# A change to a kernel

A Trainium2 kernel in Tile for eight cores. Each change is traced through the code before it is run; then its result is given, and at the end why.

## The inputs

From the reference program:

~~~python
kernel_name = 'mk_xattn_ffn_d1_seqx_r8_46d9ff'
~~~

The reference program's inputs, by name, type and shape, before any split over the cores:

~~~text
x: bfloat16 [64, 64, 128]
ctx_2048: bfloat16 [64, 64, 256]
mask_BxS2_fk1: bfloat16 [64, 64]
L0_xattn_W_src: bfloat16 [256, 256]
L0_xattn_b_src: bfloat16 [256]
L0_xattn_W_tgt: bfloat16 [128, 128]
L0_xattn_b_tgt: bfloat16 [128]
L0_xattn_W_out: bfloat16 [128, 256]
L0_xattn_b_out: bfloat16 [128]
L0_ffn_w_gate: bfloat16 [352, 128]
L0_ffn_w_up: bfloat16 [352, 128]
L0_ffn_w_down: bfloat16 [128, 352]
~~~

## The kernel

This version passes the check below.

~~~python
import ml_dtypes
import numpy as np
import concourse.bass as bass
import concourse.tile as tile
from concourse import mybir
from concourse.libnrt import (
    TRN2_NUM_CORES_PER_NODE,
    PhysicalAddress,
    get_dma_mask_from_physical,
    logical_to_physical_core_id,
)
F32 = mybir.dt.float32
F16 = mybir.dt.float16
BF16 = mybir.dt.bfloat16
BF16_NP = ml_dtypes.bfloat16
ALU = mybir.AluOpType
ACTF = mybir.ActivationFunctionType
X = mybir.AxisListType.X
NEG = -1.0e30
MMIN = 1.0 + 2.0 ** -7
MFAC = 2.0 ** 22 * (1.0 - 2.0 ** -8)
TIE = 1.0 - 2.0 ** -22
NCH = 2
CH = [(0, 128), (128, 128), (256, 96)]
def input_shard_spec():
    c8 = ("core_a", "core_b", "hbm")
    return {
        "x": (c8, None, None),
        "ctx_2048": (c8, None, None),
        "mask_BxS2_fk1": (c8, None),
        "L0_ffn_w_gate": (c8, None),
        "L0_ffn_w_up": (c8, None),
        "L0_ffn_w_down": (c8, None),
    }
def _consts():
    p = np.arange(128)
    ident = np.eye(128, dtype=np.float32)
    hm = np.repeat((p[:, None] // 16 == np.arange(8)[None, :]).astype(np.float32), 64, axis=1)
    sel = np.zeros((128, 4, 2, 64), np.float32)
    for g in range(4):
        for par in range(2):
            sel[2 * g + par, g, par, :] = 1.0
    mt = np.zeros((128, 4, 2, 64), np.float32)
    for b in range(8):
        mt[32 + b, b // 2, b % 2, :] = 1.0
    return np.concatenate([ident, hm, sel.reshape(128, 512), mt.reshape(128, 512)], 1).astype(BF16_NP)
def kernel(tc, ins, outs):
    nc = tc.nc
    x, ctx, mask = ins["x"], ins["ctx_2048"], ins["mask_BxS2_fk1"]
    out = outs[0]
    const_d = nc.inline_tensor(_consts())
    V, S, G, T = nc.vector, nc.scalar, nc.gpsimd, nc.tensor
    with tc.sbuf_pool(name="sb", bufs=1) as sb, tc.psum_pool(name="p0", bufs=3) as p0, tc.psum_pool(
        name="p1", bufs=3
    ) as p1, tc.psum_pool(name="px", bufs=2) as px:
        S.preload_act_table_set("natural_log_exp_and_others")
        x_sb = sb.tile([128, NCH, 2, 128], BF16, name="x_sb")
        ctx_sb = sb.tile([128, NCH, 2, 256], BF16, name="ctx_sb")
        idb_t = sb.tile([128, 128], BF16, name="idb")
        hm_t = sb.tile([128, 512], BF16, name="hm")
        c2 = sb.tile([128, 1024], BF16, name="c2")
        idb = idb_t[:]
        hm = hm_t[:].rearrange("p (h s) -> p h s", h=8)
        selm = c2[:, 0:512].rearrange("p (h s) -> p h s", h=8)
        mT = c2[:, 512:1024].rearrange("p (a b) -> p a b", a=4)
        wsrc = sb.tile([128, 2, 256], BF16, name="wsrc")
        wtgt = sb.tile([128, 128], BF16, name="wtgt")
        wout = sb.tile([128, 256], BF16, name="wout")
        wal = sb.tile([128, 352], BF16, name="wal")
        mbc = sb.tile([128, 512], BF16, name="mbc")
        mrow = sb.tile([64, 64], BF16, name="mrow")
        bc3 = sb.tile([128, 3], BF16, name="bc3")
        bo_r = sb.tile([1, 128], BF16, name="bo_r")
        V.memset(wal[:].bitcast(F32), 0.0)
        nc.sync.dma_start(
            x_sb[:].rearrange("p c i d -> p c (i d)"),
            x[:, :, :].flatten_outer_dims().rearrange("(c p i) d -> p c (i d)", c=NCH, i=2),
        )
        nc.sync.dma_start(idb, const_d[:, 0:128])
        nc.sync.dma_start(
            ctx_sb[:].rearrange("p c i d -> p c (i d)"),
            ctx[:, :, :].flatten_outer_dims().rearrange("(c p i) d -> p c (i d)", c=NCH, i=2),
        )
        nc.sync.dma_start(wsrc[:], ins["L0_xattn_W_src"][:, :].rearrange("(o p) f -> p o f", p=128))
        nc.sync.dma_start(wtgt[:], ins["L0_xattn_W_tgt"][:, :])
        nc.sync.dma_start(bc3[:, 0:2], ins["L0_xattn_b_src"][:].rearrange("(k p) -> p k", k=2))
        nc.sync.dma_start(bc3[:, 2:3], ins["L0_xattn_b_tgt"][:].rearrange("(p o) -> p o", o=1))
        nc.sync.dma_start(hm_t[:], const_d[:, 128:640])
        nc.sync.dma_start(c2[:], const_d[:, 640:1664])
        nc.sync.dma_start(mrow[32:40, :], mask[:, :])
        nc.sync.dma_start(mbc[:], mask[:, :].flatten().partition_broadcast(128))
        G.dma_start(wal[0:44, 0:128], ins["L0_ffn_w_gate"][:, :])
        G.dma_start(wal[44:88, 0:128], ins["L0_ffn_w_up"][:, :])
        G.dma_start(wal[96:112, :], ins["L0_ffn_w_down"][:, :])
        nc.sync.dma_start(wout[:], ins["L0_xattn_W_out"][:, :])
        nc.sync.dma_start(bo_r[:], ins["L0_xattn_b_out"][:].rearrange("(o p) -> o p", o=1))
        every = sb.tile([128, NCH, 8, 256], BF16, name="every")
        wall = sb.tile([128, 8, 136], F16, name="wall")
        wsend = sb.tile([128, 136], F16, name="wsend")
        vst_all = sb.tile([128, 8, 4, 34], F16, name="vst")
        hq_all = sb.tile([128, NCH, 2, 384], BF16, name="hq_all")
        eps = sb.tile([128, 1], F32, name="eps")
        mh = sb.tile([128, 2], F32, name="mh")
        ph = sb.tile([128, 2], F32, name="ph")
        ones_b = sb.tile([1, 128], BF16, name="ones_b")
        zeros = sb.tile([128, 512], BF16, name="zeros")
        V.memset(zeros[:].bitcast(F32), 0.0)
        V.memset(eps[:], 1e-5)
        V.memset(mh[:], -0.5)
        V.memset(ph[:], 0.5)
        V.memset(ones_b[:], 1.0)
        V.memset(vst_all[:].rearrange("p a b c -> p (a b c)").bitcast(F32), 0.0)
        V.memset(vst_all[0:64, :, :, 32:33], 1.0)
        V.memset(vst_all[64:128, :, :, 33:34], 1.0)
        V.memset(wsend[:, 120:136], 0.0)
        V.memset(hq_all[:, :, :, 352:384], 0.0)
        G.memset(every[:].rearrange("p a b c -> p (a b c)").bitcast(F32), 0.0)
        idf = sb.tile([128, 128], F32, name="idf")
        id16 = sb.tile([128, 128], F16, name="id16")
        xn = sb.tile([128, NCH, 2, 128], F32, name="xn")
        def ln1_stats(c):
            st = sb.tile([128, 2, 6], F32, name=f"st1{c}")
            mv = sb.tile([128, 2, 2], F32, name=f"mv1{c}")
            for i in range(2):
                V.bn_stats(st[:, i, :], x_sb[:, c, i, :])
            for i in range(2):
                V.bn_aggr(mv[:, i, :], st[:, i, :])
            return mv
        def ln1_rstd(c, mv):
            rs = sb.tile([128, 2], F32, name=f"rs1{c}")
            S.activation(rs[:], mv[:, :, 1], ACTF.Ln, bias=eps[:])
            S.activation(rs[:], rs[:], ACTF.Exp, scale=-0.5)
            return rs
        def ln1_norm(c, mv, rs):
            nb = sb.tile([128, 2], F32, name=f"nb1{c}")
            V.scalar_tensor_tensor(nb[:], mv[:, :, 0], -1.0, rs[:], ALU.mult, ALU.mult)
            for i in range(2):
                if c == 0:
                    V.tensor_scalar(
                        xn[:, c, i, :], x_sb[:, c, i, :], rs[:, i : i + 1], nb[:, i : i + 1], ALU.mult, ALU.add
                    )
                else:
                    S.activation(
                        xn[:, c, i, :], x_sb[:, c, i, :], ACTF.Identity, bias=nb[:, i : i + 1], scale=rs[:, i : i + 1]
                    )
        def quant_steps(src, out_ap, nblk, tag, parts=128, norm=None, fin=None, pre=None):
            n = nblk * 16
            am = sb.tile([128, nblk], F32, name=f"am_{tag}")
            sc = sb.tile([128, nblk], F32, name=f"sc_{tag}")
            inv = sb.tile([128, nblk], F32, name=f"inv_{tag}")
            a = sb.tile([128, n], F32, name=f"a_{tag}")
            m = sb.tile([128, n], F32, name=f"m_{tag}")
            P = slice(0, parts)
            blk = lambda t: t.rearrange("p (b k) -> p b k", k=16)
            bc = lambda t: t.unsqueeze(2).broadcast_to([parts, nblk, 16])
            V.tensor_reduce(am[P], blk(src), X, ALU.max, apply_absolute_value=True)
            if norm is None:
                V.tensor_scalar(inv[P], am[P], 1.0 / 6.0 / TIE, 1e-12 / TIE, ALU.mult, ALU.max)
                V.reciprocal(inv[P], inv[P])
                (pre or V).tensor_tensor(blk(a[P]), blk(src), bc(inv[P]), ALU.mult)
                G.tensor_scalar(sc[P], am[P], 1.0 / 6.0, 1e-12, ALU.mult, ALU.max)
            else:
                sd, rs = norm
                hb = nblk // 2
                for i in range(2):
                    H = slice(hb * i, hb * i + hb)
                    V.tensor_scalar(inv[P, H], am[P, H], 1e12 / 6.0, sd[:, i : i + 1], ALU.mult, ALU.max)
                V.reciprocal(inv[P], inv[P])
                V.scalar_tensor_tensor(blk(a[P]), blk(src), 1e12 * TIE, bc(inv[P]), ALU.mult, ALU.mult)
                half = lambda t: t.rearrange("p (i b) -> p i b", i=2)
                G.tensor_tensor(
                    half(sc[P]), half(am[P]), rs.unsqueeze(2).broadcast_to([parts, 2, hb]), ALU.mult
                )
                G.tensor_scalar(sc[P], sc[P], 1.0 / 6.0, 1e-12, ALU.mult, ALU.max)
            yield
            S.activation(m[P], a[P], ACTF.Abs, scale=MFAC)
            yield
            V.scalar_tensor_tensor(a[P], m[P], MMIN * MFAC, a[P], ALU.max, ALU.add)
            V.scalar_tensor_tensor(a[P], m[P], MMIN * MFAC, a[P], ALU.max, ALU.subtract, reverse1=True)
            (fin or V).tensor_tensor(blk(out_ap), blk(a[P]), bc(sc[P]), ALU.mult)
            yield
        wsT = sb.tile([128, 2, 256], BF16, name="wsT")
        wtT = sb.tile([128, 128], F32, name="wtT")
        bcol = sb.tile([128, 3], F32, name="bcol")
        ps_of = [lambda shape, dt, name: p0.tile(shape, dt, name=name, tag="w0"),
                 lambda shape, dt, name: p1.tile(shape, dt, name=name, tag="w1")]
        def ctx_T(c):
            pct = ps_of[c]([128, 2, 2, 128], BF16, "pct")
            for k in range(2):
                for i in range(2):
                    T.transpose(pct[:, k, i, :], ctx_sb[:, c, i, 128 * k : 128 * k + 128], idb)
            ctxT = sb.tile([128, 2, 256], BF16, name=f"ctxT{c}")
            for k in range(2):
                S.copy(ctxT[:, k].rearrange("d (p i) -> d i p", i=2), pct[:, k])
            return ctxT
        def x_T(c):
            pxn = ps_of[c]([128, 2, 128], F32, "pxn")
            for i in range(2):
                T.transpose(pxn[:, i, :], xn[:, c, i, :], idf[:])
            xnT = sb.tile([128, 256], F32, name=f"xnT{c}")
            S.copy(xnT[:].rearrange("d (p i) -> d i p", i=2), pxn[:])
            return xnT
        def keys(c, ctxT):
            pk = ps_of[c]([128, 256], F32, "pk")
            for k in range(2):
                T.matmul(pk[:], wsT[:, k, 0:128], ctxT[:, k, :], start=(k == 0), stop=(k == 1))
            kf = sb.tile([128, 256], F16, name=f"kf{c}")
            S.activation(kf[:], pk[:], ACTF.Identity, bias=bcol[:, 0:1])
            return kf
        def key_pads(pr, kf, kp, e=V):
            e.tensor_tensor(
                kp[:, 2 * pr : 2 * pr + 2],
                kf[:, 128 * pr : 128 * pr + 128]
                .rearrange("p (b s) -> p b s", b=2)
                .unsqueeze(2)
                .broadcast_to([128, 2, 8, 64]),
                hm.unsqueeze(1).broadcast_to([128, 2, 8, 64]),
                ALU.mult,
            )
        def queries(c, xnT):
            pq = ps_of[c]([128, 256], F32, "pq")
            T.matmul(pq[:], wtT[:], xnT[:], start=True, stop=True)
            qf = sb.tile([128, 256], F16, name=f"qf{c}")
            mk = mbc[:, 256 * c : 256 * c + 256]
            V.scalar_tensor_tensor(qf[:], pq[:], bcol[:, 2:3], mk, ALU.add, ALU.mult)
            return qf
        def values(c, ctxT):
            pv = ps_of[c]([128, 4, 4, 16], F32, "pv")
            for b in range(4):
                for r in range(2):
                    for k in range(2):
                        T.matmul(
                            pv[64 * r : 64 * r + 64, b],
                            ctxT[:, k, 64 * b : 64 * b + 64],
                            wsT[:, k, 128:256].rearrange("p (g r d) -> p g r d", r=2, d=16)[:, :, r, :],
                            start=(k == 0),
                            stop=(k == 1),
                            tile_position=(0, 64 * r),
                        )
            vst = vst_all[:, 4 * c : 4 * c + 4]
            S.copy(vst[0:64, :, :, 0:16], pv[0:64])
            S.copy(vst[64:128, :, :, 16:32], pv[64:128])
            return vst
        x1s = [px.tile([128, 2, 128], F32, name=f"x1{c}", tag="x1") for c in range(NCH)]
        def mask_scores(c, pr):
            ps = ps_of[c]([128, 512], F32, "ps")
            T.matmul(ps[:], mT[:, 2 * c + pr], selm.rearrange("p h s -> p (h s)"), start=True, stop=False)
            return ps
        def row_scores(c, pr, ps, qf, kp, negm):
            for bb in range(2):
                b = 2 * pr + bb
                T.matmul(
                    ps[64 * bb : 64 * bb + 64, :],
                    qf[:, 64 * b : 64 * b + 64],
                    kp[:, b].rearrange("p h s -> p (h s)"),
                    start=False,
                    stop=True,
                    tile_position=(0, 64 * bb),
                )
            V.tensor_reduce(negm[:, pr, :], ps[:].rearrange("p (h s) -> p h s", h=8), X, ALU.max, negate=True)
        def max_rows(c, pr, negm):
            pmx = ps_of[c]([8, 128], BF16, "pmx")
            T.transpose(pmx[:], negm[:, pr, :], idb)
            (V.tensor_copy if c == 0 else S.copy)(mT[0:8, 2 * c + pr, :], pmx[:])
        def probs(c, pr, qf, kp, pT):
            st = ps_of[c]([128, 4, 128], F32, "st")
            for g in range(4):
                T.matmul(
                    st[:, g, :],
                    selm[:, 2 * g : 2 * g + 2, :].rearrange("p h s -> p (h s)"),
                    mT[:, 2 * c + pr, :],
                    start=True,
                    stop=False,
                )
                for bb in range(2):
                    b = 2 * pr + bb
                    T.matmul(
                        st[:, g, 64 * bb : 64 * bb + 64],
                        kp[:, b, 2 * g : 2 * g + 2, :].rearrange("p h s -> p (h s)"),
                        qf[:, 64 * b : 64 * b + 64],
                        start=False,
                        stop=(bb == 1),
                    )
            S.activation(pT[:, pr], st[:], ACTF.Exp)
        def weighted(pr, po, pT, vst):
            for bb in range(2):
                for g in range(4):
                    T.matmul(
                        po[64 * bb : 64 * bb + 64, 4 * pr + g, :],
                        pT[:, pr, g, 64 * bb : 64 * bb + 64],
                        vst[:, 2 * pr + bb, g, :],
                        start=True,
                        stop=True,
                        tile_position=(0, 64 * bb),
                    )
        def divide(c, po):
            rd = sb.tile([128, 8, 2], F32, name=f"rd{c}")
            V.reciprocal(rd[:], po[:, :, 32:34])
            on = sb.tile([128, 8, 2, 16], F32, name=f"on{c}")
            V.tensor_tensor(
                on[:],
                po[:, :, 0:32].rearrange("p a (r d) -> p a r d", r=2),
                rd[:].unsqueeze(3).broadcast_to([128, 8, 2, 16]),
                ALU.mult,
            )
            return on
        def o_T(c, on):
            pot = ps_of[c]([128, 2, 128], F32, "pot")
            for pr in range(2):
                T.transpose(pot[:, pr, :], on[:, 4 * pr : 4 * pr + 4].rearrange("p a r d -> p (a r d)"), idf[:])
            oT = sb.tile([128, 256], F32, name=f"oT{c}")
            S.copy(oT[:], pot[:].rearrange("p a b -> p (a b)"))
            return oT
        def project_out(c, src, half):
            sv = src[:].rearrange("d (p i) -> d i p", i=2)
            for i in range(2):
                T.matmul(x1s[c][:, i, :], sv[:, i], woT[:, half, :], start=False, stop=True, skip_group_check=True)
        def residual(c):
            T.matmul(x1s[c][:], idb, x_sb[:, c], start=True, stop=True)
            for part in boe2:
                T.matmul(
                    x1s[c][:], ones_b[:], part[:].unsqueeze(1).broadcast_to([1, 2, 128]),
                    start=False, stop=True, skip_group_check=True,
                )
        woT = sb.tile([128, 2, 128], F32, name="woT")
        boe = sb.tile([1, 128], F32, name="boe")
        boe2 = [sb.tile([1, 128], BF16, name=f"boe{k}") for k in "hl"]
        bor_f = sb.tile([1, 128], F32, name="bor_f")
        wq = sb.tile([128, 352], F16, name="wq")
        wquant = quant_steps(wal[:], wq[:], 22, "w", fin=G, pre=G)
        negm = [sb.tile([128, 2, 8], BF16, name=f"negm{c}") for c in range(NCH)]
        pT = [sb.tile([128, 2, 4, 128], F16, name=f"pT{c}") for c in range(NCH)]
        kp = [sb.tile([128, 4, 8, 64], F16, name=f"kp{c}") for c in range(NCH)]
        def norm2(c):
            x1c = x1s[c]
            st = sb.tile([128, 2, 6], F32, name=f"st2{c}")
            mv = sb.tile([128, 2, 2], F32, name=f"mv2{c}")
            sd = sb.tile([128, 2], F32, name=f"sd2{c}")
            rs = sb.tile([128, 2], F32, name=f"rs2{c}")
            nm = sb.tile([128, 2], F32, name=f"nm2{c}")
            ve = sb.tile([128, 2], F32, name=f"ve2{c}")
            for i in range(2):
                V.bn_stats(st[:, i, :], x1c[:, i, :])
            for i in range(2):
                V.bn_aggr(mv[:, i, :], st[:, i, :])
            if c:
                V.tensor_scalar(nm[:], mv[:, :, 0], -1.0, None, ALU.mult)
            G.tensor_scalar(ve[:], mv[:, :, 1], 1e-5, None, ALU.add)
            G.tensor_tensor(sd[:], ve[:], ph[:], ALU.pow)
            G.tensor_tensor(rs[:], ve[:], mh[:], ALU.pow)
            xc = sb.tile([128, 2, 128], F32, name=f"xc{c}")
            for i in range(2):
                if c == 0:
                    V.tensor_scalar(xc[:, i, :], x1c[:, i, :], mv[:, i, 0:1], None, ALU.subtract)
                else:
                    S.activation(xc[:, i, :], x1c[:, i, :], ACTF.Identity, bias=nm[:, i : i + 1])
            return xc, sd, rs
        xq = [sb.tile([128, 256], F16, name=f"xq{c}") for c in range(NCH)]
        def xq_steps(c, xc, sd, rs):
            return quant_steps(xc[:].rearrange("p i f -> p (i f)"), xq[c][:], 16, f"x{c}", norm=(sd[:], rs[:]))
        def xq_T(c):
            pxq = ps_of[c]([128, 256], F16, "pxq")
            for i in range(2):
                T.transpose(pxq[:, 128 * i : 128 * i + 128], xq[c][:, 128 * i : 128 * i + 128], id16[:])
            xqT = sb.tile([128, 256], F16, name=f"xqT{c}")
            S.copy(xqT[:], pxq[:])
            return xqT
        def gate_up(c, i, xqT):
            pg = ps_of[c]([128, 8, 44], F32, "pg")
            pu = ps_of[c]([128, 8, 44], F32, "pu")
            T.matmul(pg[:], xqT[:, 128 * i : 128 * i + 128], wall[:, :, 0:44], start=True, stop=True)
            T.matmul(pu[:], xqT[:, 128 * i : 128 * i + 128], wall[:, :, 44:88], start=True, stop=True)
            h = sb.tile([128, 352], F32, name=f"h{c}{i}")
            S.activation(h[:], pg[:].rearrange("p a b -> p (a b)"), ACTF.Silu)
            return h, pu
        def h_steps(c, i, h, pu, fin):
            V.tensor_tensor(h[:], h[:], pu[:].rearrange("p a b -> p (a b)"), ALU.mult)
            return quant_steps(h[:], hq_all[:, c, i, 0:352], 22, f"h{c}{i}", fin=fin, pre=G if c == 0 else V)
        ob = [sb.tile([128, 2, 128], BF16, name=f"ob{c}") for c in range(NCH)]
        def down(c, i):
            pht = ps_of[c]([128, 3, 128], BF16, "pht")
            for k in range(3):
                T.transpose(pht[:, k, :], hq_all[:, c, i, 128 * k : 128 * k + 128], idb)
            hT = sb.tile([128, 3, 128], BF16, name=f"hT{c}{i}")
            S.copy(hT[:], pht[:])
            for k in range(3):
                T.matmul(
                    x1s[c][:, i, :],
                    hT[:, k, :],
                    wall[:, :, 88 + 16 * k : 104 + 16 * k],
                    start=False,
                    stop=True,
                    skip_group_check=True,
                )
            S.copy(ob[c][:, i], x1s[c][:, i])
        ET = mybir.EngineType
        order = {ET.DVE, ET.Activation, ET.PE}
        with tc.manual_schedule(engines=order):
            wu = ps_of[0]([128, 512], F32, "wu")
            for _ in range(7):
                T.matmul(wu[:], zeros[:, 0:128], zeros[:], start=True, stop=True)
            def keep_clock(c, n):
                wu = ps_of[c]([128, 512], F32, "wu")
                for _ in range(n):
                    T.matmul(wu[:], zeros[:, 0:128], zeros[:], start=True, stop=True)
            mv0 = ln1_stats(0)
            rs0 = ln1_rstd(0, mv0)
            V.tensor_copy(idf[:], idb)
            G.tensor_copy(id16[:], idb)
            mv1 = ln1_stats(1)
            rs1 = ln1_rstd(1, mv1)
            ln1_norm(0, mv0, rs0)
            ctxT0 = ctx_T(0)
            pw = p1.tile([128, 5, 128], BF16, name="pw", tag="w1")
            for o in range(2):
                for k in range(2):
                    T.transpose(pw[:, 2 * k + o, :], wsrc[:, o, 128 * k : 128 * k + 128], idb)
            T.transpose(pw[:, 4, :], wtgt[:], idb)
            V.tensor_copy(wsT[:].rearrange("p k o -> p (k o)"), pw[:, 0:4, :].rearrange("p a b -> p (a b)"))
            V.tensor_scalar(wtT[:], pw[:, 4, :], 0.25, None, ALU.mult)
            xnT0 = x_T(0)
            V.tensor_copy(bcol[:, 0:2], bc3[:, 0:2])
            V.tensor_scalar(bcol[:, 2:3], bc3[:, 2:3], 0.25, None, ALU.mult)
            kf0 = keys(0, ctxT0)
            ln1_norm(1, mv1, rs1)
            V.tensor_scalar(
                selm[32:40], mrow[32:40].unsqueeze(1).broadcast_to([8, 8, 64]), 0.0, NEG, ALU.is_equal, ALU.mult
            )
            key_pads(0, kf0, kp[0])
            qf0 = queries(0, xnT0)
            key_pads(1, kf0, kp[0])
            vst0 = values(0, ctxT0)
            pwo = ps_of[1]([128, 2, 128], BF16, "pwo")
            T.transpose(pwo[:, 0, :], wout[:, 0:128], idb)
            T.transpose(pwo[:, 1, :], wout[:, 128:256], idb)
            S.copy(woT[:], pwo[:])
            ps00 = mask_scores(0, 0)
            ps01 = mask_scores(0, 1)
            row_scores(0, 0, ps00, qf0, kp[0], negm[0])
            row_scores(0, 1, ps01, qf0, kp[0], negm[0])
            G.tensor_copy(bor_f[:], bo_r[:])
            pbo = ps_of[1]([1, 128], F32, "pbo")
            T.matmul(pbo[:], bcol[:, 1:2], woT[:, 1, :], start=True, stop=True)
            ctxT1 = ctx_T(1)
            max_rows(0, 0, negm[0])
            xnT1 = x_T(1)
            max_rows(0, 1, negm[0])
            V.tensor_tensor(boe[:], pbo[:], bor_f[:], ALU.add)
            G.tensor_copy(boe2[0][:], boe[:])
            G.tensor_tensor(boe2[1][:], boe[:], boe2[0][:], ALU.subtract)
            next(wquant)
            probs(0, 0, qf0, kp[0], pT[0])
            kf1 = keys(1, ctxT1)
            probs(0, 1, qf0, kp[0], pT[0])
            next(wquant)
            key_pads(0, kf1, kp[1])
            key_pads(1, kf1, kp[1], G)
            po0 = ps_of[0]([128, 8, 34], F32, "po")
            weighted(0, po0, pT[0], vst0)
            qf1 = queries(1, xnT1)
            weighted(1, po0, pT[0], vst0)
            on0 = divide(0, po0)
            ps10 = mask_scores(1, 0)
            vst1 = values(1, ctxT1)
            row_scores(1, 0, ps10, qf1, kp[1], negm[1])
            oT0 = o_T(0, on0)
            residual(0)
            project_out(0, xnT0, 0)
            next(wquant)
            ps11 = mask_scores(1, 1)
            row_scores(1, 1, ps11, qf1, kp[1], negm[1])
            project_out(0, oT0, 1)
            max_rows(1, 0, negm[1])
            max_rows(1, 1, negm[1])
            pwq = ps_of[0]([128, 136], F16, "pwq")
            T.transpose(pwq[:, 0:88], wq[0:88, 0:128], id16[0:88, 0:88])
            for k, (o, n) in enumerate(CH):
                T.transpose(pwq[0:n, 88 + 16 * k : 104 + 16 * k], wq[96:112, o : o + n], id16[96:112, 96:112])
            S.copy(wsend[:, 0:120], pwq[:, 0:120])
            S.copy(wsend[0:96, 120:136], pwq[0:96, 120:136])
        with tc.collective(
            replica_groups=[list(range(8))], shared_outs=[wall[:], every[:]], sems=1 + NCH
        ) as cc:
            inc = cc.remote_dma_broadcast_einops(
                wall[:], wsend[:], remote_sem=cc.sems[0], repeat="R p f -> S p R f"
            )
            cc.wait_inc(cc.sems[0], inc, acquire=[wall[:]])
            def send(c, ob):
                obf = ob[:].rearrange("p i d -> p (i d)")
                node = TRN2_NUM_CORES_PER_NODE
                for arm in tc.SwitchCoreId([mybir.EngineType.Pool]):
                    rank = arm.logical % 8
                    lg = arm.logical % node
                    phys = lambda l: logical_to_physical_core_id(l, arm.node_id_4 & 1, trn_type="TRN2")
                    root = phys(lg - rank)
                    if rank:
                        pa = PhysicalAddress.from_phys(root)
                        mk = get_dma_mask_from_physical(phys(lg), root)
                        cc.remote_dma(
                            every[:, c, rank, :],
                            obf,
                            remote_sem=cc.sems[1 + c],
                            pid=pa.pnc,
                            routing_id=pa.rid,
                            dma_engine_mask=mk,
                        )
                    else:
                        n = sum(bin(get_dma_mask_from_physical(phys(lg + r), root)).count("1") for r in range(1, 8))
                        cc.wait_inc(cc.sems[1 + c], n, acquire=[every[:]])
            def store(c, ob):
                ovw = out[:, :, :].flatten_outer_dims().rearrange("(r c p i) d -> c p r (i d)", r=8, c=NCH, i=2)
                nc.sync.dma_start(ovw[c][:, 1:8], every[:, c, 1:8, :])
                nc.scalar.dma_start(ovw[c][:, 0], ob[:].rearrange("p i d -> p (i d)"))
            with tc.manual_schedule(engines={ET.Activation, ET.PE}):
                n0 = norm2(0)
                probs(1, 0, qf1, kp[1], pT[1])
                probs(1, 1, qf1, kp[1], pT[1])
                S.preload_act_table_set("silu_and_others")
                q0 = xq_steps(0, *n0)
                next(q0), next(q0)
                residual(1)
                project_out(1, xnT1, 0)
                po1 = ps_of[1]([128, 8, 34], F32, "po")
                weighted(0, po1, pT[1], vst1)
                weighted(1, po1, pT[1], vst1)
                on1 = divide(1, po1)
                keep_clock(0, 4)
                next(q0)
                oT1 = o_T(1, on1)
                keep_clock(0, 2)
                project_out(1, oT1, 1)
                xqT0 = xq_T(0)
                n1 = norm2(1)
                g00 = gate_up(0, 0, xqT0)
                g01 = gate_up(0, 1, xqT0)
                q1 = xq_steps(1, *n1)
                next(q1), next(q1)
                h00 = h_steps(0, 0, *g00, G)
                next(h00), next(h00)
                next(q1)
                xqT1 = xq_T(1)
                g10 = gate_up(1, 0, xqT1)
                h01 = h_steps(0, 1, *g01, G)
                next(h01), next(h01)
                g11 = gate_up(1, 1, xqT1)
                next(h00)
                keep_clock(0, 4)
                down(0, 0)
                h10 = h_steps(1, 0, *g10, G)
                next(h10), next(h10)
                next(h01)
                h11 = h_steps(1, 1, *g11, V)
                next(h11), next(h11)
                keep_clock(0, 4)
                down(0, 1)
                keep_clock(0, 6)
                next(h10)
                next(h11)
                down(1, 0)
                down(1, 1)
            for c in range(NCH):
                send(c, ob[c])
                store(c, ob[c])
~~~

## The check

Each version is built for the chip and then run in the instruction-level simulator with its race detector on. The run must end, and the outputs must be finite and agree with the reference within bounds. A version can fail by a data race, a semaphore race, a deadlock, NaN or inf, wrong values, a read of memory that it has not written, or a refusal by the build. The simulator fills memory that was never written with NaN and refuses most reads of bytes that still belong to an earlier tile. Tile gives a tile its slot at its first write; tiles of one tag take their slots in the order in which the code first writes them, while other ready work may be reordered; a deadlock over slots is found when the kernel is built.

## Change 1, to the kernel above

~~~diff
--- before.py
+++ after.py
@@ -153,7 +153,15 @@
             P = slice(0, parts)
             blk = lambda t: t.rearrange("p (b k) -> p b k", k=16)
             bc = lambda t: t.unsqueeze(2).broadcast_to([parts, nblk, 16])
-            V.tensor_reduce(am[P], blk(src), X, ALU.max, apply_absolute_value=True)
+            if pre is not None and parts == 128 and tag[0] == "h":
+                t = sb.tile([128, nblk, 8], F32, name=f"t_{tag}")
+                lo = blk(src)
+                G.tensor_tensor(t[:], lo[:, :, 0:8], lo[:, :, 8:16], ALU.abs_max)
+                G.tensor_tensor(t[:, :, 0:4], t[:, :, 0:4], t[:, :, 4:8], ALU.max)
+                G.tensor_tensor(t[:, :, 0:2], t[:, :, 0:2], t[:, :, 2:4], ALU.max)
+                G.tensor_tensor(am[P], t[:, :, 0], t[:, :, 1], ALU.max)
+            else:
+                V.tensor_reduce(am[P], blk(src), X, ALU.max, apply_absolute_value=True)
             if norm is None:
                 V.tensor_scalar(inv[P], am[P], 1.0 / 6.0 / TIE, 1e-12 / TIE, ALU.mult, ALU.max)
                 V.reciprocal(inv[P], inv[P])
@@ -337,23 +345,17 @@
             mv = sb.tile([128, 2, 2], F32, name=f"mv2{c}")
             sd = sb.tile([128, 2], F32, name=f"sd2{c}")
             rs = sb.tile([128, 2], F32, name=f"rs2{c}")
-            nm = sb.tile([128, 2], F32, name=f"nm2{c}")
             ve = sb.tile([128, 2], F32, name=f"ve2{c}")
             for i in range(2):
                 V.bn_stats(st[:, i, :], x1c[:, i, :])
             for i in range(2):
                 V.bn_aggr(mv[:, i, :], st[:, i, :])
-            if c:
-                V.tensor_scalar(nm[:], mv[:, :, 0], -1.0, None, ALU.mult)
             G.tensor_scalar(ve[:], mv[:, :, 1], 1e-5, None, ALU.add)
             G.tensor_tensor(sd[:], ve[:], ph[:], ALU.pow)
             G.tensor_tensor(rs[:], ve[:], mh[:], ALU.pow)
             xc = sb.tile([128, 2, 128], F32, name=f"xc{c}")
             for i in range(2):
-                if c == 0:
-                    V.tensor_scalar(xc[:, i, :], x1c[:, i, :], mv[:, i, 0:1], None, ALU.subtract)
-                else:
-                    S.activation(xc[:, i, :], x1c[:, i, :], ACTF.Identity, bias=nm[:, i : i + 1])
+                V.tensor_scalar(xc[:, i, :], x1c[:, i, :], mv[:, i, 0:1], None, ALU.subtract)
             return xc, sd, rs
         xq = [sb.tile([128, 256], F16, name=f"xq{c}") for c in range(NCH)]
         def xq_steps(c, xc, sd, rs):
@@ -375,7 +377,7 @@
             return h, pu
         def h_steps(c, i, h, pu, fin):
             V.tensor_tensor(h[:], h[:], pu[:].rearrange("p a b -> p (a b)"), ALU.mult)
-            return quant_steps(h[:], hq_all[:, c, i, 0:352], 22, f"h{c}{i}", fin=fin, pre=G if c == 0 else V)
+            return quant_steps(h[:], hq_all[:, c, i, 0:352], 22, f"h{c}{i}", fin=fin, pre=G if c == 0 else None)
         ob = [sb.tile([128, 2, 128], BF16, name=f"ob{c}") for c in range(NCH)]
         def down(c, i):
             pht = ps_of[c]([128, 3, 128], BF16, "pht")
@@ -472,6 +474,7 @@
             project_out(0, oT0, 1)
             max_rows(1, 0, negm[1])
             max_rows(1, 1, negm[1])
+            n0 = norm2(0)
             pwq = ps_of[0]([128, 136], F16, "pwq")
             T.transpose(pwq[:, 0:88], wq[0:88, 0:128], id16[0:88, 0:88])
             for k, (o, n) in enumerate(CH):
@@ -512,19 +515,18 @@
                 nc.sync.dma_start(ovw[c][:, 1:8], every[:, c, 1:8, :])
                 nc.scalar.dma_start(ovw[c][:, 0], ob[:].rearrange("p i d -> p (i d)"))
             with tc.manual_schedule(engines={ET.Activation, ET.PE}):
-                n0 = norm2(0)
                 probs(1, 0, qf1, kp[1], pT[1])
                 probs(1, 1, qf1, kp[1], pT[1])
-                S.preload_act_table_set("silu_and_others")
                 q0 = xq_steps(0, *n0)
                 next(q0), next(q0)
+                S.preload_act_table_set("silu_and_others")
                 residual(1)
-                project_out(1, xnT1, 0)
                 po1 = ps_of[1]([128, 8, 34], F32, "po")
                 weighted(0, po1, pT[1], vst1)
                 weighted(1, po1, pT[1], vst1)
                 on1 = divide(1, po1)
-                keep_clock(0, 4)
+                project_out(1, xnT1, 0)
+                keep_clock(0, 2)
                 next(q0)
                 oT1 = o_T(1, on1)
                 keep_clock(0, 2)
~~~

### Trace

1. The diff, hunk by hunk.
 - `quant_steps`: for tags starting with "h" and a non-None `pre`, the block maximum comes from four GpSimd instructions through a new SBUF tile `t_{tag}` [128, nblk, 8] F32. Otherwise the old `V.tensor_reduce` stays.
 - `norm2`: `nm` and its negation go, and `xc` for c=1 is now made by VectorE from PSUM `x1s[1]`.
 - `h_steps`: `pre` is G for c=0 and None for c=1.
 - First schedule: `n0 = norm2(0)` is added after `max_rows(1, 1, ...)`.
 - Second schedule: `norm2(0)` leaves, the Silu table preload moves behind `next(q0), next(q0)`, `project_out(1, xnT1, 0)` moves behind `divide(1, po1)`, and one `keep_clock(0, 4)` becomes `(0, 2)`.

2. Which calls take the new branch? Tag "w" has `pre=G`, but `tag[0] == "h"` is false. Tags "x0" and "x1" have `pre` None. "h00" and "h01" have G and parts 128, so they branch; "h10" and "h11" have None and keep the reduce. For those, `(pre or V)` still gives VectorE, as before.

3. Does the tree give the block maximum? `src` is `h[:]`, 352 columns, so `blk(src)` is [128, 22, 16].
 - First instruction: `lo[:, :, 0:8]` with `lo[:, :, 8:16]` under `abs_max` gives 8 values per block. Taken as max(|a|, |b|), which the name says, lane k holds max(|h[k]|, |h[k+8]|).
 - Second: lanes 0..3 take the max with lanes 4..7. Third: lanes 0..1 with lanes 2..3. Fourth: lane 0 with lane 1, into `am[P]` [128, 22].
 - Elements 0, 7, 8 and 15 of a block all reach lane 0 or 1: 7 and 15 meet in lane 7, then go to lane 3, then to lane 1. The result is the maximum of 16 magnitudes, with no rounding, and equals the old reduce.

4. Do the in-place steps read written bytes? The first instruction writes all of `t[:]`. The second's output is exactly its first input, and its second input, lanes 4..7, is disjoint. The third and fourth read only lanes 0..3 and 0..1. Every lane read has been written.

5. Could one Pool instruction see stale bytes of the previous one? The Trainium skill warns that consecutive Pool instructions are no barrier between Q7 cores when one reads partitions that a different core wrote. Here each instruction covers partitions 0..127 for input and output alike, so core k rereads only its own 16 partitions. Tile also tracks the dependencies through `t` and emits the semaphores.

6. Are the operands legal on GpSimd? `h` is an SBUF tile (`sb.tile([128, 352], F32, ...)`); the PSUM operand `pu` is consumed earlier by `V.tensor_tensor(h[:], h[:], pu...)`. `t` and `am` are SBUF F32. No PSUM operand reaches Pool. `ALU.max` already runs on Pool in `G.tensor_scalar(sc[P], ...)`, while two-tensor forms already run with mult, subtract and pow. Whether `abs_max` is accepted in a Pool two-tensor form is not stated by the Trainium skill; the printed lines show no rule against it. This stays a residual build risk.

7. Does the local `t` spoil a name? The lambdas `blk`, `bc` and `half` bind their own parameter `t`, and `T` is the tensor engine under another case. The tile names `t_h00` and `t_h01` are distinct; each is 22*8*4 = 704 bytes per partition, 1408 in all. Small growth.

8. Is `x1s[0]` complete when the moved `norm2(0)` reads it? In the first schedule the PE order is `residual(0)`, `project_out(0, xnT0, 0)`, `mask_scores(1, 1)`, `row_scores(1, 1)`, `project_out(0, oT0, 1)`, then the `max_rows` transposes. All three contributions precede `norm2(0)` in code, so the read waits for the last. The next writer of that bank is `down(0, 0)`, much later, and it follows the V reads as a tracked dependency.

9. Can the fixed VectorE order of the first schedule now jam? Appended are `bn_stats`, `bn_aggr` and `tensor_scalar` of c=0. They wait for PE's `project_out(0, oT0, 1)`, which needs `oT0` (an ACT copy from `on0`, divided earlier by V). The V reduces that `max_rows(1, ·)` needs come before the appended operations. Remaining in that block are PE transposes of `wq` and ACT copies, whose V producers lie in `next(wquant)`, earlier too. `norm2(0)` takes no w0 or w1 slot. No edge points backward.
 `eps`, `ph` and `mh` are memset near the top, so the pow operands are written.

10. Does c=1 without `nm` still have a source? `xc` uses `mv[:, i, 0:1]`, written by `bn_aggr` in both halves, as a pointer scalar from SBUF; the tensor input is PSUM. One PSUM tensor input is allowed. x - mean replaces x + (-mean): the same value. No remaining line names `nm`.

11. Is the moved preload safe? `next(q0)` twice emits V work and then `S.activation(m[P], a[P], ACTF.Abs, ...)`, so ACT runs Exp, Exp, Abs, preload. Abs is one of the cheap functions that both of these table sets hold, so it works under either set. Silu first occurs in `gate_up(0, 0, ...)`, after the preload. ACT waits at Abs for V and G results of `xc`, which need only `x1s[0]`, not a later ACT instruction: no cycle.

12. Does moving `project_out(1, xnT1, 0)` break accumulation? `residual(1)` starts the bank with `start=True` over [128, 2, 128]; later matmuls use `start=False`. The moved pair still follows it, and `project_out(1, oT1, 1)` and then `norm2(1)` still come after. `weighted` writes a different bank: `po1` has tag w1, `x1s[1]` sits in pool px. Addition order changes nothing beyond rounding.

13. Slots: w1 in the second block is still st, st, po, pot and so on; w0 is still wu, wu, pxq, pg, pu, pg, pu. With three slots, `pg` of g01 takes the slot that `pxq` frees by `S.copy(xqT[:], pxq[:])`, and `pu` of g01 waits for a Silu already ahead in the ACT order. The shortened `keep_clock` still writes its tile before anything else, and nobody reads it. VectorE is unfixed there, so the slower Pool tree delays `next(h00)` without reversing an edge.

14. Remote sends, `cc.sems` counts and stores are untouched; `ob[c]` keeps its producers.

15. Weighing: no ordering, value or slot fault follows from the printed lines. The riskiest new access is the moved read of `x1s[0]`, closed by `project_out(0, oT0, 1)` preceding it in code. The remaining doubt is the build's view of `ALU.abs_max` on Pool. The forecast is a pass.

Verdict before the run: it passes the check (chance of passing: 73 in 100).

### Result

The version was refused by the build.

~~~text
AssertionError: tensor_tensor on nc.gpsimd: abs_max with in0 dt.float32, in1 dt.float32 and out dt.float32 has no Pool-engine datapath: with a floating-point out the Pool engine runs only pow, or add, subtract and mult on floating-point inputs (neuron-cc: NCC_IBIR766 "the Pool engine only supports pow/add/subtract/mult for float TensorTensor", or NCC_IXCG966 / NCC_IXCG083 when in0 is a 32- or 64-bit integer); use nc.vector.tensor_tensor
~~~

## Trying a fix

The build refuses a `tensor_tensor` on `nc.gpsimd` with `abs_max`, both inputs and the output float32: with a floating-point output Pool runs only pow, add, subtract and mult. The line is `G.tensor_tensor(t[:], lo[:, :, 0:8], lo[:, :, 8:16], ALU.abs_max)`, first reached for tag "h00". Step 6 left this operator as a doubt, but the three following `G.tensor_tensor` lines with `ALU.max` break the same rule; the working `G.tensor_scalar(..., ALU.max)` is another instruction form. A repair has to supply the exact block maximum of magnitudes from an engine that has it. A maximum built from the permitted subtract and add would round. The tree's only gain was leaving VectorE, so the proven `V.tensor_reduce` serves every tag again; the moved `norm2(0)`, preload and projection, and the VectorE `xc`, stay.

~~~diff
--- before.py
+++ after.py
@@ -154,13 +154,5 @@
             blk = lambda t: t.rearrange("p (b k) -> p b k", k=16)
             bc = lambda t: t.unsqueeze(2).broadcast_to([parts, nblk, 16])
-            if pre is not None and parts == 128 and tag[0] == "h":
-                t = sb.tile([128, nblk, 8], F32, name=f"t_{tag}")
-                lo = blk(src)
-                G.tensor_tensor(t[:], lo[:, :, 0:8], lo[:, :, 8:16], ALU.abs_max)
-                G.tensor_tensor(t[:, :, 0:4], t[:, :, 0:4], t[:, :, 4:8], ALU.max)
-                G.tensor_tensor(t[:, :, 0:2], t[:, :, 0:2], t[:, :, 2:4], ALU.max)
-                G.tensor_tensor(am[P], t[:, :, 0], t[:, :, 1], ALU.max)
-            else:
-                V.tensor_reduce(am[P], blk(src), X, ALU.max, apply_absolute_value=True)
+            V.tensor_reduce(am[P], blk(src), X, ALU.max, apply_absolute_value=True)
             if norm is None:
                 V.tensor_scalar(inv[P], am[P], 1.0 / 6.0 / TIE, 1e-12 / TIE, ALU.mult, ALU.max)
~~~

All four illegal Pool instructions go, and the reduce that replaces them passed in the version before the change. No other Pool two-tensor line uses a maximum. What the refusal could have hidden lies in the rest of the change, such as `norm2(0)` inside the fixed VectorE order, the VectorE `xc`, the later preload and the moved `project_out(1, xnT1, 0)`. Their producers all come earlier in code, `residual(1)` still opens its bank, and no slot order changes, so a second fault looks unlikely. Chance of passing: 91 in 100.

The patched version passed the check.

The pass confirms that the build accepts the version without the tree, and that the moved `norm2(0)`, preload and projection and the VectorE `xc` pass beside it; none was tested alone, nor was the patched version run on a chip. The patch cures the fault for the check and adds no order beyond the old reduce's. It gives up moving the block maxima of "h00" and "h01" to Pool.

## Why change 1 failed

The operator list belongs to the instruction form as well as to the engine and the output dtype; the rule comes from the build's message. What protected these lines before the change was that every block maximum was a `V.tensor_reduce`, and every two-tensor instruction on Pool used mult, subtract or pow. The tree was the first to ask Pool for a maximum of two tensors.

On a chip. The build refuses this version, so no program exists and nothing reaches a chip.

The trace in hindsight. Step 6 went wrong. It reached the right place and named `abs_max`, then left it as a residual risk because "the printed lines show no rule against it".

It also set beside it that `ALU.max` "already runs on Pool" in `G.tensor_scalar(sc[P], ...)`. That is a tensor-scalar instruction and says nothing about the two-tensor form. Sorting the passing kernel's Pool `tensor_tensor` lines by operator gives only mult, subtract and pow. Both `abs_max` and two-tensor `max` were new to that form, so four instructions lacked a precedent, not one. Such a list is no proof of a ban, but it shows where the forecast had nothing to rest on.

Step 15 kept the doubt, again for `ALU.abs_max` alone, and forecast a pass with it open. Its finding of no ordering, value or slot fault is in line with the pass of the patched version, which keeps the moves that steps 8 to 13 traced.

To carry over. When a change moves an elementwise step to GpSimd, check each operator against that exact instruction form and dtype: a `tensor_tensor` on Pool with float inputs and a float output takes only pow, add, subtract and mult, and `max` in a `tensor_scalar` is no precedent for it.
